# A change to a kernel

A Trainium2 kernel in Tile for eight cores. Each change is traced through the code before it is run; then its result is given, and at the end why.

## The inputs

From the reference program:

~~~python
kernel_name = 'mk_audio_tower_d1_tok_audfeat512_r4_ba0586'
~~~

The reference program's inputs, by name, type and shape, before any split over the cores:

~~~text
x: bfloat16 [16, 8008, 1]
L0_tok_W: bfloat16 [128, 64]
L0_tok_pos_embed: bfloat16 [1, 250, 128]
L0_attn_A: bfloat16 [2, 128, 16]
L0_attn_D_skip: bfloat16 [2, 128]
L0_attn_WB: bfloat16 [2, 128, 16]
L0_attn_bB: bfloat16 [2, 16]
L0_attn_WC: bfloat16 [2, 128, 16]
L0_attn_bC: bfloat16 [2, 16]
L0_attn_Wdt: bfloat16 [2, 128, 128]
L0_attn_bdt: bfloat16 [2, 128]
L0_attn_Wlin: bfloat16 [2, 128, 128]
L0_attn_blin: bfloat16 [2, 128]
L0_attn_Wdec: bfloat16 [128, 128]
L0_attn_bdec: bfloat16 [128]
L0_ffn_Wr: bfloat16 [128, 8]
L0_ffn_br: bfloat16 [8]
L0_ffn_W1: bfloat16 [8, 128, 512]
L0_ffn_b1: bfloat16 [8, 512]
L0_ffn_W2: bfloat16 [8, 512, 128]
L0_ffn_b2: bfloat16 [8, 128]
~~~

## The kernel

This version passes the check below.

~~~python
from concourse import mybir, bass
from concourse.masks import make_identity
from concourse.mybir import AluOpType as ALU, ActivationFunctionType as ACT
BF = mybir.dt.bfloat16
HF = mybir.dt.float16
F32 = mybir.dt.float32
L = 249
P = 125
LP = 2 * P
D, N, E, FF = 128, 16, 8, 512
NG = 16
XL = 8008
def input_shard_spec():
    return {"x": (("core_a", "core_b", "hbm"), None, None)}
def kernel(tc, ins, outs):
    nc = tc.nc
    out = outs[0]
    V, S, G, T = nc.vector, nc.scalar, nc.gpsimd, nc.tensor
    x, pos = ins["x"], ins["L0_tok_pos_embed"]
    def dram(t, offset, ap):
        a = t[tuple(slice(None) for _ in t.shape)]
        return bass.AP(a.tensor, offset, ap)
    with tc.sbuf_pool(name="const", bufs=1) as cp, tc.sbuf_pool(name="work", bufs=1) as wp, \
            tc.psum_pool(name="ps", bufs=1) as pp, tc.tile_pool(name="dr", bufs=1, space=bass.MemoryType.DRAM) as dp:
        def ct(shape, dt, name):
            return cp.tile(shape, dt, name=name)
        bufs_of = {"A": 2, "E": 2, "O": 1, "G": 1, "H": 1, "X": 1}
        def bank(shape, tag, name):
            return pp.tile(shape, F32, name=name, tag=tag, bufs=bufs_of[tag])
        S.preload_act_table_set("natural_log_exp_and_others")
        xr = ct([P, 2, 2, 64], BF, "xr")
        post = ct([P, 2, D], BF, "post")
        wtok = ct([D, 64], BF, "wtok")
        ident = ct([128, 128], BF, "ident")
        make_identity(nc, ident[:])
        wdt = ct([D, 2, D], BF, "wdt")
        wlin = ct([D, 2, D], BF, "wlin")
        wb = ct([D, 2, N], BF, "wb")
        wc = ct([D, 2, N], BF, "wc")
        at = ct([D, 2, N], BF, "at")
        wdec = ct([D, D], BF, "wdec")
        vr = ct([10, 128], BF, "vr")
        w1 = ct([D, E, FF], BF, "w1")
        w1z = ct([D, E, FF], BF, "w1z")
        w1p = ct([D, E, FF], HF, "w1p")
        w2 = ct([128, E, 4, D], BF, "w2")
        b2r = ct([E, D], BF, "b2r")
        wr = ct([D, E], BF, "wr")
        wrz = ct([D, E], BF, "wrz")
        wrp = ct([D, E], HF, "wrp")
        bdr = ct([1, D], BF, "bdr")
        Q = nc.sync
        V.memset(xr[:, :, 1, :], 0.0)
        Q.dma_start(out=xr[:, :, 0, :], in_=dram(x, 0, [[64, P], [XL, 2], [1, 64]]))
        S.dma_start(out=wtok[:], in_=ins["L0_tok_W"][:, :])
        Q.dma_start(out=xr[:P - 1, :, 1, :], in_=dram(x, 32, [[64, P - 1], [XL, 2], [1, 64]]))
        S.dma_start(out=post[:], in_=pos[0, :, :].rearrange("(p q) d -> p q d", q=2))
        Q.dma_start(out=at[:], in_=ins["L0_attn_A"].rearrange("i k e -> k i e"))
        S.dma_start(out=wdt[:], in_=ins["L0_attn_Wdt"].rearrange("i k e -> k i e"))
        Q.dma_start(out=vr[2:4, :], in_=ins["L0_attn_bdt"][:, :])
        S.dma_start(out=wb[:], in_=ins["L0_attn_WB"].rearrange("i k e -> k i e"))
        Q.dma_start(out=vr[0:2, :], in_=ins["L0_attn_D_skip"][:, :])
        S.dma_start(out=wc[:], in_=ins["L0_attn_WC"].rearrange("i k e -> k i e"))
        Q.dma_start(out=vr[4:6, :], in_=ins["L0_attn_blin"][:, :])
        S.dma_start(out=vr[6:8, :].rearrange("p (j n) -> p j n", n=N), in_=dram(ins["L0_attn_bB"], 0, [[N, 2], [0, 8], [1, N]]))
        Q.dma_start(out=vr[8:10, :].rearrange("p (j n) -> p j n", n=N), in_=dram(ins["L0_attn_bC"], 0, [[N, 2], [0, 8], [1, N]]))
        def late_loads():
            Q.dma_start(out=wlin[:], in_=ins["L0_attn_Wlin"].rearrange("i k e -> k i e"))
            Q.dma_start(out=wdec[:], in_=ins["L0_attn_Wdec"][:, :])
            Q.dma_start(out=bdr[:], in_=dram(ins["L0_attn_bdec"], 0, [[D, 1], [1, D]]))
            Q.dma_start(out=b2r[:], in_=ins["L0_ffn_b2"][:, :])
            Q.dma_start(out=wr[:], in_=ins["L0_ffn_Wr"][:, :])
            Q.dma_start(out=wrz[:], in_=dram(ins["L0_ffn_Wr"], 0, [[0, D], [1, E]]))
            for e in range(0, E, 2):
                Q.dma_start(out=w1[:, e:e + 2, :], in_=ins["L0_ffn_W1"][e:e + 2].rearrange("e d f -> d e f"))
                Q.dma_start(out=w1z[:, e:e + 2, :], in_=dram(ins["L0_ffn_W1"], e * D * FF, [[0, D], [D * FF, 2], [1, FF]]))
                Q.dma_start(out=w2[:, e:e + 2, :, :], in_=ins["L0_ffn_W2"][e:e + 2].rearrange("e (p c) d -> p e c d", c=4))
        s0 = ct([128, 128, N], BF, "s0")
        V.tensor_copy(s0[:], ident[:].unsqueeze(2).to_broadcast([128, 128, N]))
        ones = ct([1, 128], BF, "ones")
        G.memset(ones[:], 1.0)
        epst = ct([128, 1], F32, "epst")
        G.memset(epst[:], 1e-5)
        c30 = ct([128, 1], F32, "c30")
        G.memset(c30[:], 30.0)
        z = ct([128, 248], BF, "z")
        G.memset(z[:], 0.0)
        G.memset(z[:, 120:128], 1.0)
        G.affine_select(out=z[:, 120:128], in_=z[:, 120:128], compare_op=ALU.is_ge, fill=0.0, base=0,
                        pattern=[[-16, 8]], channel_multiplier=1)
        G.affine_select(out=z[:, 120:128], in_=z[:, 120:128], compare_op=ALU.is_ge, fill=0.0, base=15,
                        pattern=[[16, 8]], channel_multiplier=-1)
        NA = 4
        a_t = [ct([128, 4, L], F32, f"a{k}") for k in range(NA)]
        for k in range(NA):
            G.memset(a_t[k][:, :, 0:1], 0.0)
        yb = [[ct([128, LP], HF, f"yb{i}{b}") for b in range(2)] for i in range(2)]
        rb = [[ct([128, LP], HF, f"rb{i}{b}") for b in range(2)] for i in range(2)]
        xn2 = [ct([P, 2, D], HF, f"xn2{b}") for b in range(2)]
        for i in range(2):
            G.memset(xn2[i][:, :, 0:1], 1.0)
            for b in range(2):
                G.memset(rb[i][b][:, L:], 0.0)
        sela = ct([128, 2, 128, N], BF, "sela")
        wbrep = ct([D, 2, 8, N], BF, "wbrep")
        wcrep = ct([D, 2, 8, N], BF, "wcrep")
        cols = ct([128, 10], F32, "cols")
        nbdt = ct([128, 2], F32, "nbdt")
        dgd = ct([128, 2, 128], BF, "dgd")
        wf = ct([D, D], HF, "wf")
        brow = ct([1, D], HF, "brow")
        blb = ct([128, 1], BF, "blb")
        wlt = ct([D, D], BF, "wlt")
        wt = ct([64, D], BF, "wt")
        xt = ct([64, 2, 2, P], BF, "xt")
        def stats(h, n, tag):
            st = wp.tile([P, n, 6], F32, name="st" + tag)
            mv = wp.tile([P, n, 2], F32, name="mv" + tag)
            ln = wp.tile([P, n], F32, name="ln" + tag)
            rs = wp.tile([P, n], F32, name="rs" + tag)
            for q in range(n):
                V.bn_stats(st[:, q, :], h[:, q, :])
            for q in range(n):
                V.bn_aggr(mv[:, q, :], st[:, q, :])
            S.activation(ln[:], mv[:, :, 1], ACT.Ln, bias=epst[:P, 0:1])
            S.activation(rs[:], ln[:], ACT.Exp, scale=-0.5)
            return mv, rs
        def normalize(h, xn, mv, rs, lo):
            for q in range(2):
                V.tensor_scalar(xn[:, q, lo:], h[:, q, lo:], mv[:, q, 0:1], rs[:, q:q + 1], ALU.subtract, ALU.mult)
        def tok(h, b, first, close):
            for q in range(2):
                T.matmul(h[:, q, :], lhsT=xt[:, b, q, :], rhs=wt[:], start=(first and q == 0), stop=False, skip_group_check=True)
            T.matmul(h.rearrange("p q d -> p (q d)"), lhsT=ident[:P, :P], rhs=post[:].rearrange("p q d -> p (q d)"),
                     start=False, stop=close, skip_group_check=True)
        def untokens(ps, xn):
            v = ps.rearrange("d (p q) -> d q p", q=2)
            for q in range(2):
                T.matmul(v[:, q, :], lhsT=xn[:, q, :], rhs=ident[:P, :P], start=(q == 0), stop=(q == 1), skip_group_check=True)
        st_ = {}
        xn = [wp.tile([P, 2, D], HF, name=f"xn{b}") for b in range(2)]
        def tokens(b):
            px = bank([64, 2, P], "AE"[b], "px")
            for q in range(2):
                T.matmul(px[:, q, :], lhsT=xr[:, b, q, :], rhs=ident[:P, :P], start=(q == 0), stop=(q == 1), skip_group_check=True)
            V.tensor_copy(xt[:, b], px[:])
            h1 = bank([P, 2, D], "HX"[b], "h1")
            tok(h1[:], b, True, True)
            mv, rs = stats(h1, 2, f"t{b}")
            normalize(h1, xn[b], mv, rs, 0)
            py = bank([128, 512], "AE"[b], "py")
            untokens(py[:, :LP], xn[b])
            S.copy(yb[0][b][:], py[:, :LP])
        def pro_a(i, b):
            y = yb[i][b]
            if i == 1:
                pl = bank([128, 512], "G", "pl")
                T.matmul(pl[:, :LP], lhsT=wlin[:, 0, :], rhs=rb[0][b][:], start=True, stop=True)
                S.activation(y[:], pl[:, :LP], ACT.Identity, bias=cols[:, 4:5])
            yv = y[:, 0:L]
            pd = bank([128, 512], "G", "pd")
            T.matmul(pd[:, :L], lhsT=wdt[:, i, :], rhs=yv, start=True, stop=True)
            def t(name, dt):
                return wp.tile([128, L], dt, name=name, tag=name, bufs=2)
            rr, ee, ll = t("rr", F32), t("ee", F32), t("ll", F32)
            dt, u, bb, cb = t("dt", HF), t("u", HF), t("bb", HF), t("cb", HF)
            S.activation(rr[:], pd[:, :L], ACT.Relu, bias=nbdt[:, i:i + 1], scale=-1.0)
            S.activation(ee[:], rr[:], ACT.Exp, bias=c30[:, 0:1], scale=-1.0)
            S.activation(ll[:], ee[:], ACT.Ln, bias=1.0)
            st_[i, b] = (dt, u, bb, cb, yv, pd, ll)
        def pro_bc(i, b):
            dt, u, bb, cb, yv, pd, ll = st_[i, b]
            for wrep, dst, k, tag in ((wbrep, bb, 6, "X"), (wcrep, cb, 8, "X")):
                pbc = bank([128, 512], tag, "pbc")
                T.matmul(pbc[:, :L], lhsT=wrep[:, i].rearrange("k j n -> k (j n)"), rhs=yv, start=True, stop=True)
                S.activation(dst[:], pbc[:, :L], ACT.Identity, bias=cols[:, k + i:k + i + 1])
        def pro_b(i, b):
            dt, u, bb, cb, yv, pd, ll = st_[i, b]
            V.scalar_tensor_tensor(dt[:], pd[:, :L], cols[:, 2 + i:3 + i], ll[:], ALU.add, ALU.max)
            V.tensor_tensor(u[:], dt[:], yv, ALU.mult)
        uscr = [dp.tile([8, NG, L], HF, name=f"uscr{b}") for b in range(2)]
        def spread(b):
            u = st_[1, b][1]
            Q.dma_start(out=uscr[b][:].rearrange("j g l -> g j l"), in_=u[:])
            for s in range(1, 4):
                ue = wp.tile([128, 4, L], HF, name="ue", tag="ue", bufs=6)
                src = uscr[b][:]
                Q.dma_start(out=ue[:].rearrange("p g l -> p (g l)"), in_=bass.AP(src.tensor, src.offset + s * 4 * L, [[NG * L, 8], [0, N], [1, 4 * L]]))
                st_["ue", 8 + 4 * b + s] = ue
        def place(s):
            return s // 8, (s // 4) % 2, (s % 4) * 4
        def front(s):
            i, b, g0 = place(s)
            dt, u, bb, cb, yv, pd, ll = st_[i, b]
            if g0 == 0:
                po = bank([128, 512], "O", "po")
                st_["po", i, b] = po
            a = a_t[s % NA]
            st_["a", s] = a
            byd = ("ue", s) in st_
            if not byd:
                st_["ue", s] = wp.tile([128, 4, L], HF, name="ue", tag="ue", bufs=6)
            ue = st_["ue", s]
            for k in range(0, 4, 2):
                pa = bank([128, 512], "A", "pa")
                for m in range(2):
                    g = g0 + k + m
                    T.matmul(pa[:, m * L:m * L + L], lhsT=sela[:, i, g * 8:g * 8 + 8, :].rearrange("d j n -> d (j n)"), rhs=dt[:], start=(m == 0), stop=(m == 1), skip_group_check=True)
                S.activation(a[:, k:k + 2, 1:], pa[:, :2 * L].rearrange("p (g l) -> p g l", g=2)[:, :, 1:], ACT.Exp)
                if not byd:
                    pu = bank([128, 512], "E", "pu")
                    for m in range(2):
                        g = g0 + k + m
                        T.matmul(pu[:, m * L:m * L + L], lhsT=s0[:, g * 8:g * 8 + 8, :].rearrange("d j n -> d (j n)"), rhs=u[:], start=(m == 0), stop=(m == 1), skip_group_check=True)
                    S.copy(ue[:, k:k + 2, :], pu[:, :2 * L].rearrange("p (g l) -> p g l", g=2))
        def btmul(s, parts=1):
            i, b, g0 = place(s)
            bb = st_[i, b][2]
            bt = wp.tile([128, 4, L], HF, name="bt", tag="bt", bufs=3)
            st_["bt", s] = bt
            ng = 4 // parts
            for k in range(0, 4, ng):
                V.tensor_tensor(bt[:, k:k + ng], st_["ue", s][:, k:k + ng], bb[:].unsqueeze(1).to_broadcast([128, ng, L]), ALU.mult)
        def scan(s, parts=1):
            ht = wp.tile([128, 4, L], HF, name="ht", tag="ht", bufs=3)
            st_["ht", s] = ht
            ng = 4 // parts
            for k in range(0, 4, ng):
                V.tensor_tensor_scan(ht[:, k:k + ng].rearrange("p g c -> p (g c)"), st_["a", s][:, k:k + ng].rearrange("p g l -> p (g l)"),
                                     st_["bt", s][:, k:k + ng].rearrange("p g c -> p (g c)"), 0.0, ALU.mult, ALU.add)
        def cmul(s, eng=(None, None)):
            i, b, g0 = place(s)
            cb = st_[i, b][3]
            hc = wp.tile([128, 4, L], HF, name="hc", tag="hc", bufs=3)
            st_["hc", s] = hc
            for k in range(0, 4, 2):
                (eng[k // 2] or G).tensor_tensor(hc[:, k:k + 2, :], st_["ht", s][:, k:k + 2, :], cb[:].unsqueeze(1).to_broadcast([128, 2, L]), ALU.mult)
        def red(s):
            i, b, g0 = place(s)
            po = st_["po", i, b]
            if g0 == 0:
                T.matmul(po[:, :L], lhsT=dgd[:, i, :], rhs=st_[i, b][4], start=True, stop=False, skip_group_check=True)
            for k in range(4):
                g = g0 + k
                T.matmul(po[:, :L], lhsT=z[:, 120 - 8 * g:248 - 8 * g], rhs=st_["hc", s][:, k, :], start=False, stop=(g == NG - 1), skip_group_check=True)
        def epilogue(i, b):
            S.activation(rb[i][b][:, :L], st_["po", i, b][:, :L], ACT.Relu)
        def t2(b, shape, name, dt=F32):
            return wp.tile(shape, dt, name=f"{name}{b}")
        def head_h2(b):
            h2 = bank([P, 2, D], "HO"[b], "h2")
            st_["h2", b] = h2
            tok(h2[:], b, True, False)
            rv = rb[1][b][:].rearrange("d (p q) -> d q p", q=2)
            for q in range(2):
                T.matmul(h2[:, q, :], lhsT=ones[:, :P], rhs=brow[:], start=False, stop=False, skip_group_check=True)
                T.matmul(h2[:, q, :], lhsT=ones[:, :P], rhs=bdr[:], start=False, stop=False, skip_group_check=True)
                T.matmul(h2[:, q, :], lhsT=rv[:, q, :], rhs=wf[:], start=False, stop=(q == 1), skip_group_check=True)
        def head_stats(b):
            st_["ln", b] = stats(st_["h2", b], 2, f"m{b}")
        def head_norm(b):
            normalize(st_["h2", b], xn2[b], *st_["ln", b], 1)
        def head_xm(b):
            pq = bank([128, 512], "G", "pq")
            untokens(pq[:, :LP], xn2[b])
            xm = t2(b, [128, LP], "xm", HF)
            st_["xm", b] = xm
            S.copy(xm[:], pq[:, :LP])
        def router(b):
            xv = st_["xm", b][:].rearrange("d (p q) -> d q p", q=2)
            h2 = st_["h2", b]
            pr = bank([P, 2, E], "G", "pr")
            for q in range(2):
                T.matmul(pr[:, q, :], lhsT=xv[:, q, :], rhs=wrp[:], start=(q == 0), stop=(q == 1), skip_group_check=True)
            t = lambda shape, name, dt=F32: t2(b, shape, name, dt)
            lg, mx, ex, mk = t([P, 2, E], "lg"), t([P, 2, 8], "mx"), t([P, 2, E], "ex"), t([P, 2, E], "mk")
            sm, cw, cwb = t([P, 2], "sm"), t([P, 2, E], "cw"), t([P, 2, E], "cwb", HF)
            V.tensor_copy(lg[:], pr[:])
            for q in range(2):
                V.max(mx[:, q, :], lg[:, q, :])
            V.tensor_tensor(ex[:], lg[:], mx[:, :, 0:1].to_broadcast([P, 2, E]), ALU.subtract)
            S.activation(ex[:], ex[:], ACT.Exp)
            V.tensor_tensor(mk[:], lg[:], mx[:, :, 1:2].to_broadcast([P, 2, E]), ALU.is_ge)
            V.reduce_sum(sm[:], ex[:], axis=mybir.AxisListType.X)
            V.reciprocal(sm[:], sm[:])
            V.tensor_tensor(mk[:], mk[:], sm[:].unsqueeze(2).to_broadcast([P, 2, E]), ALU.mult)
            V.tensor_tensor(cw[:], ex[:], mk[:], ALU.mult)
            V.tensor_copy(cwb[:], cw[:])
            pc = bank([E, 2, P], "G", "pc")
            cwt = t([E, 2, P], "cwt", HF)
            for q in range(2):
                T.matmul(pc[:, q, :], lhsT=cwb[:, q, :], rhs=ident[:P, :P], start=(q == 0), stop=(q == 1), skip_group_check=True)
            V.tensor_copy(cwt[:], pc[:])
            for q in range(2):
                T.matmul(h2[:, q, :], lhsT=cwt[:, q, :], rhs=b2r[:], start=False, stop=(q == 1), skip_group_check=True)
            acc = t([P, 2, D], "acc")
            S.copy(acc[:], h2[:])
            st_["m", b] = (cw, acc, t([P, 2, D], "mine", BF))
        def up(b, e, tags, dve=()):
            w1v = w1p[:, e, :].rearrange("d (p c) -> d c p", c=4)
            hh = wp.tile([128, 4, LP], HF, name="hh", tag="hh", bufs=10)
            st_["hh", b, e] = hh
            for c in range(0, 4, 2):
                k = e * 2 + c // 2
                ph = bank([128, 512], tags[k % len(tags)], "ph")
                for m in range(2):
                    T.matmul(ph[:, m * LP:m * LP + LP], lhsT=w1v[:, c + m, :], rhs=st_["xm", b][:], start=(m == 0), stop=(m == 1), skip_group_check=True)
                dst = hh[:, c:c + 2, :].rearrange("f c t -> f (c t)")
                if k % 5 in dve:
                    V.tensor_scalar(dst, ph[:, :2 * LP], 0.0, None, ALU.max)
                else:
                    S.activation(dst, ph[:, :2 * LP], ACT.Relu)
        def down(b, e, xtags):
            cw, acc, mine = st_["m", b]
            hh = st_["hh", b, e]
            pe = bank([P, 2, D], xtags[e % len(xtags)], "pe")
            for c in range(4):
                hv = hh[:, c, :].rearrange("f (p q) -> f q p", q=2)
                for q in range(2):
                    T.matmul(pe[:, q, :], lhsT=hv[:, q, :], rhs=w2[:, e, c, :], start=(c == 0 and q == 0), stop=(c == 3 and q == 1), skip_group_check=True)
            for q in range(2):
                dst = mine if e == E - 1 else acc
                V.scalar_tensor_tensor(dst[:, q, :], pe[:, q, :], cw[:, q, e:e + 1], acc[:, q, :], ALU.mult, ALU.add)
        every = [ct([P, 8, 2, D], BF, f"every{b}") for b in range(2)]
        def gather(b):
            mine = st_["m", b][2]
            with tc.collective(replica_groups=[list(range(8))], shared_outs=[every[b][:]], sems=1) as cc:
                (recv,) = cc.sems
                cc.remote_dma_broadcast_einops(every[b][:].rearrange("p r q d -> p r (q d)"), mine[:].rearrange("p q d -> p (q d)"), remote_sem=recv, repeat="R p f -> S p R f")
                cc.wait_inc(recv, 16, acquire=[every[b][:]])
            ob = out.rearrange("(r b) l d -> b r l d", b=2)[b]
            Q.dma_start(out=ob[:, 0:248, :].rearrange("r (p q) d -> p r (q d)", q=2),
                        in_=every[b][:P - 1].rearrange("p r q d -> p r (q d)"))
            S.dma_start(out=ob[:, 248:249, :].rearrange("r l d -> l r d"), in_=every[b][P - 1:P, :, 0, :])
        def weights_attn():
            V.tensor_copy(blb[:], cols[:, 5:6])
            pwl = bank([D, D], "X", "pwl")
            T.matmul(pwl[:], lhsT=wlin[:, 1, :], rhs=ident[:], start=True, stop=True)
            S.copy(wlt[:], pwl[:])
        def weights_dec():
            pwf = bank([D, D], "X", "pwf")
            T.matmul(pwf[:], lhsT=wlt[:], rhs=wdec[:], start=True, stop=True)
            pb = bank([1, D], "H", "pb")
            T.matmul(pb[:], lhsT=blb[:], rhs=wdec[:], start=True, stop=True)
            S.copy(wf[:], pwf[:])
            S.copy(brow[:], pb[:])
        def weights_router():
            G.tensor_tensor(wrp[:], wr[:], wrz[:], ALU.subtract)
            G.dma_start(out=wrp[0:1, :], in_=dram(ins["L0_ffn_br"], 0, [[E, 1], [1, E]]))
        def weights_up(e):
            G.tensor_tensor(w1p[:, e, :], w1[:, e, :], w1z[:, e, :], ALU.subtract)
            G.dma_start(out=w1p[0:1, e, :], in_=ins["L0_ffn_b1"][e:e + 1, :])
        EN = mybir.EngineType
        with tc.manual_schedule(engines={EN.PE, EN.DVE, EN.Activation, EN.Pool}):
            pw = bank([64, D], "G", "pw")
            T.matmul(pw[:], lhsT=wtok[:], rhs=ident[:], start=True, stop=True)
            S.copy(wt[:], pw[:])
            tokens(0)
            for wsrc, wdst in ((wb, wbrep), (wc, wcrep)):
                G.tensor_copy(wdst[:], wsrc[:].unsqueeze(2).to_broadcast([D, 2, 8, N]))
            pv = bank([128, 10], "O", "pv")
            T.matmul(pv[:], lhsT=vr[:], rhs=ident[:10, :10], start=True, stop=True)
            V.tensor_copy(cols[:], pv[:])
            V.tensor_scalar(nbdt[:], cols[:, 2:4], -1.0, 30.0, ALU.mult, ALU.add)
            pro_a(0, 0)
            V.tensor_tensor(sela[:, 0], s0[:], at[:, 0].unsqueeze(1).to_broadcast([128, 128, N]), ALU.mult)
            pro_b(0, 0)
            pro_bc(0, 0)
            for i in range(2):
                G.tensor_scalar(dgd[:, i, :], ident[:], cols[:, i:i + 1], None, ALU.mult)
            front(0)
            tokens(1)
            front(1)
            btmul(0, 2)
            for s in range(16):
                if s == 0:
                    pro_a(0, 1)
                if s == 1:
                    pro_b(0, 1)
                    pro_bc(0, 1)
                if s == 2:
                    weights_attn()
                if s == 3:
                    weights_dec()
                if s + 2 < 16:
                    front(s + 2)
                if s + 1 < 16:
                    btmul(s + 1)
                scan(s, 2 if s in (0, 15) else 1)
                cmul(s, (V, G) if s == 15 else (None, None))
                if s == 0:
                    G.tensor_tensor(sela[:, 1], s0[:], at[:, 1].unsqueeze(1).to_broadcast([128, 128, N]), ALU.mult)
                    late_loads()
                if s == 4:
                    weights_router()
                if 5 <= s <= 12:
                    weights_up(s - 5)
                if s > 0:
                    red(s - 1)
                if s in (4, 8, 12):
                    i, b, _ = place(s - 1)
                    epilogue(i, b)
                if s in (4, 8):
                    pro_a(1, s // 4 - 1)
                    pro_bc(1, s // 4 - 1)
                if s in (5, 9):
                    pro_b(1, s // 4 - 1)
                    spread(s // 4 - 1)
                if s == 12:
                    head_h2(0)
                    head_stats(0)
                if s == 13:
                    head_norm(0)
                    head_xm(0)
                    up(0, 0, "E")
                    up(0, 1, "E")
                if s == 14:
                    up(0, 2, "E")
                    up(0, 3, "E")
            red(15)
        epilogue(1, 1)
        head_h2(1)
        head_stats(1)
        head_norm(1)
        head_xm(1)
        router(0)
        for e in range(4, 8):
            up(0, e, "EA", (2, 4))
        router(1)
        for e in range(8):
            down(0, e, "XH")
            if e == 7:
                gather(0)
            up(1, e, "EA", (2, 4))
        for e in range(8):
            down(1, e, "XH")
        gather(1)
~~~

## The check

Each version is built for the chip and then run in the instruction-level simulator with its race detector on. The run must end, and the outputs must be finite and agree with the reference within bounds. A version can fail by a data race, a semaphore race, a deadlock, NaN or inf, wrong values, a read of memory that it has not written, or a refusal by the build. The simulator fills memory that was never written with NaN and refuses most reads of bytes that still belong to an earlier tile. Tile gives a tile its slot at its first write; tiles of one tag take their slots in the order in which the code first writes them, while other ready work may be reordered; a deadlock over slots is found when the kernel is built.

## Change 1, to the kernel above

~~~diff
--- before.py
+++ after.py
@@ -39,7 +39,8 @@
         wc = ct([D, 2, N], BF, "wc")
         at = ct([D, 2, N], BF, "at")
         wdec = ct([D, D], BF, "wdec")
-        vr = ct([10, 128], BF, "vr")
+        vb = ct([2, 128], BF, "vb")
+        vr = ct([8, 128], BF, "vr")
         w1 = ct([D, E, FF], BF, "w1")
         w1z = ct([D, E, FF], BF, "w1z")
         w1p = ct([D, E, FF], HF, "w1p")
@@ -50,39 +51,50 @@
         wrp = ct([D, E], HF, "wrp")
         bdr = ct([1, D], BF, "bdr")
         Q = nc.sync
-        V.memset(xr[:, :, 1, :], 0.0)
-        Q.dma_start(out=xr[:, :, 0, :], in_=dram(x, 0, [[64, P], [XL, 2], [1, 64]]))
-        S.dma_start(out=wtok[:], in_=ins["L0_tok_W"][:, :])
-        Q.dma_start(out=xr[:P - 1, :, 1, :], in_=dram(x, 32, [[64, P - 1], [XL, 2], [1, 64]]))
-        S.dma_start(out=post[:], in_=pos[0, :, :].rearrange("(p q) d -> p q d", q=2))
+        epst = ct([128, 1], F32, "epst")
+        V.memset(epst[:], 1e-5)
+        c30 = ct([128, 1], F32, "c30")
+        V.memset(c30[:], 30.0)
+        V.memset(xr[96:P, 1, 1, :], 0.0)
+        V.memset(w1z[0:1, :, :], 0.0)
+        V.memset(wrz[0:1, :], 0.0)
+        Q.dma_start(out=xr[:, 0, :, :], in_=dram(x, 0, [[64, P], [32, 2], [1, 64]]))
+        Q.dma_start(out=wtok[:], in_=ins["L0_tok_W"][:, :])
+        Q.dma_start(out=post[:], in_=pos[0, :, :].rearrange("(p q) d -> p q d", q=2))
+        Q.dma_start(out=vb[:], in_=ins["L0_attn_bdt"][:, :])
         Q.dma_start(out=at[:], in_=ins["L0_attn_A"].rearrange("i k e -> k i e"))
-        S.dma_start(out=wdt[:], in_=ins["L0_attn_Wdt"].rearrange("i k e -> k i e"))
-        Q.dma_start(out=vr[2:4, :], in_=ins["L0_attn_bdt"][:, :])
-        S.dma_start(out=wb[:], in_=ins["L0_attn_WB"].rearrange("i k e -> k i e"))
+        Q.dma_start(out=wdt[:], in_=ins["L0_attn_Wdt"].rearrange("i k e -> k i e"))
+        Q.dma_start(out=xr[:P - 1, 1, :, :], in_=dram(x, XL, [[64, P - 1], [32, 2], [1, 64]]))
+        Q.dma_start(out=wb[:], in_=ins["L0_attn_WB"].rearrange("i k e -> k i e"))
+        Q.dma_start(out=xr[P - 1:P, 1, 0, :], in_=dram(x, XL + 64 * (P - 1), [[64, 1], [1, 64]]))
+        Q.dma_start(out=wc[:], in_=ins["L0_attn_WC"].rearrange("i k e -> k i e"))
+        Q.dma_start(out=vr[4:6, :].rearrange("p (j n) -> p j n", n=N), in_=dram(ins["L0_attn_bB"], 0, [[N, 2], [0, 8], [1, N]]))
+        Q.dma_start(out=vr[6:8, :].rearrange("p (j n) -> p j n", n=N), in_=dram(ins["L0_attn_bC"], 0, [[N, 2], [0, 8], [1, N]]))
         Q.dma_start(out=vr[0:2, :], in_=ins["L0_attn_D_skip"][:, :])
-        S.dma_start(out=wc[:], in_=ins["L0_attn_WC"].rearrange("i k e -> k i e"))
-        Q.dma_start(out=vr[4:6, :], in_=ins["L0_attn_blin"][:, :])
-        S.dma_start(out=vr[6:8, :].rearrange("p (j n) -> p j n", n=N), in_=dram(ins["L0_attn_bB"], 0, [[N, 2], [0, 8], [1, N]]))
-        Q.dma_start(out=vr[8:10, :].rearrange("p (j n) -> p j n", n=N), in_=dram(ins["L0_attn_bC"], 0, [[N, 2], [0, 8], [1, N]]))
+        Q.dma_start(out=vr[2:4, :], in_=ins["L0_attn_blin"][:, :])
+        def load_up(e):
+            W = ins["L0_ffn_W1"]
+            Q.dma_start(out=w1[1:, e:e + 2, :], in_=dram(W, e * D * FF + FF, [[FF, D - 1], [D * FF, 2], [1, FF]]))
+            Q.dma_start(out=w1z[1:, e:e + 2, :], in_=dram(W, e * D * FF, [[0, D - 1], [D * FF, 2], [1, FF]]))
+        Q.dma_start(out=w1[0:1, :, :], in_=dram(ins["L0_ffn_b1"], 0, [[E * FF, 1], [1, E * FF]]))
+        load_up(0)
+        load_up(2)
         def late_loads():
             Q.dma_start(out=wlin[:], in_=ins["L0_attn_Wlin"].rearrange("i k e -> k i e"))
             Q.dma_start(out=wdec[:], in_=ins["L0_attn_Wdec"][:, :])
             Q.dma_start(out=bdr[:], in_=dram(ins["L0_attn_bdec"], 0, [[D, 1], [1, D]]))
+            load_up(4)
+            load_up(6)
+            Q.dma_start(out=wr[1:, :], in_=ins["L0_ffn_Wr"][1:, :])
+            Q.dma_start(out=wr[0:1, :], in_=dram(ins["L0_ffn_br"], 0, [[E, 1], [1, E]]))
+            Q.dma_start(out=wrz[1:, :], in_=dram(ins["L0_ffn_Wr"], 0, [[0, D - 1], [1, E]]))
             Q.dma_start(out=b2r[:], in_=ins["L0_ffn_b2"][:, :])
-            Q.dma_start(out=wr[:], in_=ins["L0_ffn_Wr"][:, :])
-            Q.dma_start(out=wrz[:], in_=dram(ins["L0_ffn_Wr"], 0, [[0, D], [1, E]]))
             for e in range(0, E, 2):
-                Q.dma_start(out=w1[:, e:e + 2, :], in_=ins["L0_ffn_W1"][e:e + 2].rearrange("e d f -> d e f"))
-                Q.dma_start(out=w1z[:, e:e + 2, :], in_=dram(ins["L0_ffn_W1"], e * D * FF, [[0, D], [D * FF, 2], [1, FF]]))
                 Q.dma_start(out=w2[:, e:e + 2, :, :], in_=ins["L0_ffn_W2"][e:e + 2].rearrange("e (p c) d -> p e c d", c=4))
         s0 = ct([128, 128, N], BF, "s0")
         V.tensor_copy(s0[:], ident[:].unsqueeze(2).to_broadcast([128, 128, N]))
         ones = ct([1, 128], BF, "ones")
         G.memset(ones[:], 1.0)
-        epst = ct([128, 1], F32, "epst")
-        G.memset(epst[:], 1e-5)
-        c30 = ct([128, 1], F32, "c30")
-        G.memset(c30[:], 30.0)
         z = ct([128, 248], BF, "z")
         G.memset(z[:], 0.0)
         G.memset(z[:, 120:128], 1.0)
@@ -104,7 +116,8 @@
         sela = ct([128, 2, 128, N], BF, "sela")
         wbrep = ct([D, 2, 8, N], BF, "wbrep")
         wcrep = ct([D, 2, 8, N], BF, "wcrep")
-        cols = ct([128, 10], F32, "cols")
+        cols = ct([128, 8], F32, "cols")
+        bdt = ct([128, 2], F32, "bdt")
         nbdt = ct([128, 2], F32, "nbdt")
         dgd = ct([128, 2, 128], BF, "dgd")
         wf = ct([D, D], HF, "wf")
@@ -116,15 +129,17 @@
         def stats(h, n, tag):
             st = wp.tile([P, n, 6], F32, name="st" + tag)
             mv = wp.tile([P, n, 2], F32, name="mv" + tag)
-            ln = wp.tile([P, n], F32, name="ln" + tag)
-            rs = wp.tile([P, n], F32, name="rs" + tag)
             for q in range(n):
                 V.bn_stats(st[:, q, :], h[:, q, :])
             for q in range(n):
                 V.bn_aggr(mv[:, q, :], st[:, q, :])
+            return mv
+        def rstd(mv, n, tag):
+            ln = wp.tile([P, n], F32, name="ln" + tag)
+            rs = wp.tile([P, n], F32, name="rs" + tag)
             S.activation(ln[:], mv[:, :, 1], ACT.Ln, bias=epst[:P, 0:1])
             S.activation(rs[:], ln[:], ACT.Exp, scale=-0.5)
-            return mv, rs
+            return rs
         def normalize(h, xn, mv, rs, lo):
             for q in range(2):
                 V.tensor_scalar(xn[:, q, lo:], h[:, q, lo:], mv[:, q, 0:1], rs[:, q:q + 1], ALU.subtract, ALU.mult)
@@ -139,15 +154,18 @@
                 T.matmul(v[:, q, :], lhsT=xn[:, q, :], rhs=ident[:P, :P], start=(q == 0), stop=(q == 1), skip_group_check=True)
         st_ = {}
         xn = [wp.tile([P, 2, D], HF, name=f"xn{b}") for b in range(2)]
-        def tokens(b):
+        def tokens_x(b):
             px = bank([64, 2, P], "AE"[b], "px")
             for q in range(2):
                 T.matmul(px[:, q, :], lhsT=xr[:, b, q, :], rhs=ident[:P, :P], start=(q == 0), stop=(q == 1), skip_group_check=True)
             V.tensor_copy(xt[:, b], px[:])
+        def tokens_h(b):
             h1 = bank([P, 2, D], "HX"[b], "h1")
             tok(h1[:], b, True, True)
-            mv, rs = stats(h1, 2, f"t{b}")
-            normalize(h1, xn[b], mv, rs, 0)
+            st_["h1", b] = h1
+        def tokens_n(b):
+            normalize(st_["h1", b], xn[b], st_["mv", b], st_["rs", b], 0)
+        def tokens_y(b):
             py = bank([128, 512], "AE"[b], "py")
             untokens(py[:, :LP], xn[b])
             S.copy(yb[0][b][:], py[:, :LP])
@@ -156,7 +174,7 @@
             if i == 1:
                 pl = bank([128, 512], "G", "pl")
                 T.matmul(pl[:, :LP], lhsT=wlin[:, 0, :], rhs=rb[0][b][:], start=True, stop=True)
-                S.activation(y[:], pl[:, :LP], ACT.Identity, bias=cols[:, 4:5])
+                S.activation(y[:], pl[:, :LP], ACT.Identity, bias=cols[:, 2:3])
             yv = y[:, 0:L]
             pd = bank([128, 512], "G", "pd")
             T.matmul(pd[:, :L], lhsT=wdt[:, i, :], rhs=yv, start=True, stop=True)
@@ -168,40 +186,41 @@
             S.activation(ee[:], rr[:], ACT.Exp, bias=c30[:, 0:1], scale=-1.0)
             S.activation(ll[:], ee[:], ACT.Ln, bias=1.0)
             st_[i, b] = (dt, u, bb, cb, yv, pd, ll)
-        def pro_bc(i, b):
+        def pro_bc(i, b, k0=0, k1=2):
             dt, u, bb, cb, yv, pd, ll = st_[i, b]
-            for wrep, dst, k, tag in ((wbrep, bb, 6, "X"), (wcrep, cb, 8, "X")):
-                pbc = bank([128, 512], tag, "pbc")
+            for wrep, dst, k, tag in ((wbrep, bb, 4, "X"), (wcrep, cb, 6, "X"))[k0:k1]:
+                pbc = bank([128, 512], "H" if (i, b) == (0, 0) else tag, "pbc")
                 T.matmul(pbc[:, :L], lhsT=wrep[:, i].rearrange("k j n -> k (j n)"), rhs=yv, start=True, stop=True)
                 S.activation(dst[:], pbc[:, :L], ACT.Identity, bias=cols[:, k + i:k + i + 1])
         def pro_b(i, b):
             dt, u, bb, cb, yv, pd, ll = st_[i, b]
-            V.scalar_tensor_tensor(dt[:], pd[:, :L], cols[:, 2 + i:3 + i], ll[:], ALU.add, ALU.max)
+            V.scalar_tensor_tensor(dt[:], pd[:, :L], bdt[:, i:i + 1], ll[:], ALU.add, ALU.max)
             V.tensor_tensor(u[:], dt[:], yv, ALU.mult)
-        uscr = [dp.tile([8, NG, L], HF, name=f"uscr{b}") for b in range(2)]
-        def spread(b):
-            u = st_[1, b][1]
-            Q.dma_start(out=uscr[b][:].rearrange("j g l -> g j l"), in_=u[:])
-            for s in range(1, 4):
-                ue = wp.tile([128, 4, L], HF, name="ue", tag="ue", bufs=6)
-                src = uscr[b][:]
+        uscr = [[dp.tile([8, NG, L], HF, name=f"uscr{i}{b}") for b in range(2)] for i in range(2)]
+        def spread(i, b, first):
+            u = st_[i, b][1]
+            src = uscr[i][b][:]
+            Q.dma_start(out=src.rearrange("j g l -> g j l"), in_=u[:])
+            for s in range(first, 4):
+                ue = wp.tile([128, 4, L], HF, name="ue", tag="ue", bufs=8)
                 Q.dma_start(out=ue[:].rearrange("p g l -> p (g l)"), in_=bass.AP(src.tensor, src.offset + s * 4 * L, [[NG * L, 8], [0, N], [1, 4 * L]]))
-                st_["ue", 8 + 4 * b + s] = ue
+                st_["ue", 8 * i + 4 * b + s] = ue
         def place(s):
             return s // 8, (s // 4) % 2, (s % 4) * 4
-        def front(s):
+        def front(s, ks=(0, 2)):
             i, b, g0 = place(s)
             dt, u, bb, cb, yv, pd, ll = st_[i, b]
-            if g0 == 0:
+            if g0 == 0 and ks[0] == 0:
                 po = bank([128, 512], "O", "po")
                 st_["po", i, b] = po
             a = a_t[s % NA]
             st_["a", s] = a
-            byd = ("ue", s) in st_
-            if not byd:
-                st_["ue", s] = wp.tile([128, 4, L], HF, name="ue", tag="ue", bufs=6)
+            byd = ("ue", s) in st_ and ("pu", s) not in st_
+            if not byd and ks[0] == 0:
+                st_["ue", s] = wp.tile([128, 4, L], HF, name="ue", tag="ue", bufs=8)
+                st_["pu", s] = True
             ue = st_["ue", s]
-            for k in range(0, 4, 2):
+            for k in ks:
                 pa = bank([128, 512], "A", "pa")
                 for m in range(2):
                     g = g0 + k + m
@@ -222,7 +241,7 @@
             for k in range(0, 4, ng):
                 V.tensor_tensor(bt[:, k:k + ng], st_["ue", s][:, k:k + ng], bb[:].unsqueeze(1).to_broadcast([128, ng, L]), ALU.mult)
         def scan(s, parts=1):
-            ht = wp.tile([128, 4, L], HF, name="ht", tag="ht", bufs=3)
+            ht = wp.tile([128, 4, L], HF, name="ht", tag="ht", bufs=4)
             st_["ht", s] = ht
             ng = 4 // parts
             for k in range(0, 4, ng):
@@ -231,7 +250,7 @@
         def cmul(s, eng=(None, None)):
             i, b, g0 = place(s)
             cb = st_[i, b][3]
-            hc = wp.tile([128, 4, L], HF, name="hc", tag="hc", bufs=3)
+            hc = wp.tile([128, 4, L], HF, name="hc", tag="hc", bufs=4)
             st_["hc", s] = hc
             for k in range(0, 4, 2):
                 (eng[k // 2] or G).tensor_tensor(hc[:, k:k + 2, :], st_["ht", s][:, k:k + 2, :], cb[:].unsqueeze(1).to_broadcast([128, 2, L]), ALU.mult)
@@ -257,9 +276,10 @@
                 T.matmul(h2[:, q, :], lhsT=ones[:, :P], rhs=bdr[:], start=False, stop=False, skip_group_check=True)
                 T.matmul(h2[:, q, :], lhsT=rv[:, q, :], rhs=wf[:], start=False, stop=(q == 1), skip_group_check=True)
         def head_stats(b):
-            st_["ln", b] = stats(st_["h2", b], 2, f"m{b}")
+            st_["mv2", b] = stats(st_["h2", b], 2, f"m{b}")
+            st_["rs2", b] = rstd(st_["mv2", b], 2, f"m{b}")
         def head_norm(b):
-            normalize(st_["h2", b], xn2[b], *st_["ln", b], 1)
+            normalize(st_["h2", b], xn2[b], st_["mv2", b], st_["rs2", b], 1)
         def head_xm(b):
             pq = bank([128, 512], "G", "pq")
             untokens(pq[:, :LP], xn2[b])
@@ -333,7 +353,7 @@
                         in_=every[b][:P - 1].rearrange("p r q d -> p r (q d)"))
             S.dma_start(out=ob[:, 248:249, :].rearrange("r l d -> l r d"), in_=every[b][P - 1:P, :, 0, :])
         def weights_attn():
-            V.tensor_copy(blb[:], cols[:, 5:6])
+            V.tensor_copy(blb[:], cols[:, 3:4])
             pwl = bank([D, D], "X", "pwl")
             T.matmul(pwl[:], lhsT=wlin[:, 1, :], rhs=ident[:], start=True, stop=True)
             S.copy(wlt[:], pwl[:])
@@ -346,37 +366,59 @@
             S.copy(brow[:], pb[:])
         def weights_router():
             G.tensor_tensor(wrp[:], wr[:], wrz[:], ALU.subtract)
-            G.dma_start(out=wrp[0:1, :], in_=dram(ins["L0_ffn_br"], 0, [[E, 1], [1, E]]))
         def weights_up(e):
             G.tensor_tensor(w1p[:, e, :], w1[:, e, :], w1z[:, e, :], ALU.subtract)
-            G.dma_start(out=w1p[0:1, e, :], in_=ins["L0_ffn_b1"][e:e + 1, :])
+        def sel(i, g):
+            V.tensor_tensor(sela[:, i, g * 8:g * 8 + 32], s0[:, g * 8:g * 8 + 32], at[:, i].unsqueeze(1).to_broadcast([128, 32, N]), ALU.mult)
         EN = mybir.EngineType
         with tc.manual_schedule(engines={EN.PE, EN.DVE, EN.Activation, EN.Pool}):
+            tokens_x(0)
             pw = bank([64, D], "G", "pw")
             T.matmul(pw[:], lhsT=wtok[:], rhs=ident[:], start=True, stop=True)
             S.copy(wt[:], pw[:])
-            tokens(0)
+            tokens_h(0)
+            st_["mv", 0] = stats(st_["h1", 0], 2, "t0")
+            st_["rs", 0] = rstd(st_["mv", 0], 2, "t0")
+            pvb = bank([128, 2], "O", "pvb")
+            T.matmul(pvb[:], lhsT=vb[:], rhs=ident[:2, :2], start=True, stop=True)
+            tokens_n(0)
+            tokens_y(0)
+            V.tensor_copy(bdt[:], pvb[:])
+            V.tensor_scalar(nbdt[:], bdt[:], -1.0, 30.0, ALU.mult, ALU.add)
             for wsrc, wdst in ((wb, wbrep), (wc, wcrep)):
                 G.tensor_copy(wdst[:], wsrc[:].unsqueeze(2).to_broadcast([D, 2, 8, N]))
-            pv = bank([128, 10], "O", "pv")
-            T.matmul(pv[:], lhsT=vr[:], rhs=ident[:10, :10], start=True, stop=True)
+            sel(0, 0)
+            tokens_x(1)
+            pro_a(0, 0)
+            tokens_h(1)
+            pv = bank([128, 8], "O", "pv")
+            T.matmul(pv[:], lhsT=vr[:], rhs=ident[:8, :8], start=True, stop=True)
+            st_["mv", 1] = stats(st_["h1", 1], 2, "t1")
             V.tensor_copy(cols[:], pv[:])
-            V.tensor_scalar(nbdt[:], cols[:, 2:4], -1.0, 30.0, ALU.mult, ALU.add)
-            pro_a(0, 0)
-            V.tensor_tensor(sela[:, 0], s0[:], at[:, 0].unsqueeze(1).to_broadcast([128, 128, N]), ALU.mult)
             pro_b(0, 0)
-            pro_bc(0, 0)
             for i in range(2):
                 G.tensor_scalar(dgd[:, i, :], ident[:], cols[:, i:i + 1], None, ALU.mult)
-            front(0)
-            tokens(1)
+            front(0, (0,))
+            pro_bc(0, 0, 0, 1)
+            front(0, (2,))
+            spread(0, 0, 3)
+            late_loads()
+            pro_bc(0, 0, 1, 2)
+            st_["rs", 1] = rstd(st_["mv", 1], 2, "t1")
+            for g in (4, 8, 12):
+                sel(0, g)
+            for e in range(4):
+                weights_up(e)
             front(1)
             btmul(0, 2)
             for s in range(16):
                 if s == 0:
+                    tokens_n(1)
+                    tokens_y(1)
+                if s == 1:
                     pro_a(0, 1)
-                if s == 1:
                     pro_b(0, 1)
+                    spread(0, 1, 1)
                     pro_bc(0, 1)
                 if s == 2:
                     weights_attn()
@@ -388,42 +430,42 @@
                     btmul(s + 1)
                 scan(s, 2 if s in (0, 15) else 1)
                 cmul(s, (V, G) if s == 15 else (None, None))
-                if s == 0:
-                    G.tensor_tensor(sela[:, 1], s0[:], at[:, 1].unsqueeze(1).to_broadcast([128, 128, N]), ALU.mult)
-                    late_loads()
+                if 2 <= s <= 5:
+                    sel(1, 4 * (s - 2))
                 if s == 4:
                     weights_router()
-                if 5 <= s <= 12:
-                    weights_up(s - 5)
-                if s > 0:
+                if s in (3, 5, 7, 9):
+                    weights_up(4 + (s - 3) // 2)
+                if s > 1 and s % 4 != 1:
+                    red(s - 2)
+                if s in (4, 8, 12):
                     red(s - 1)
-                if s in (4, 8, 12):
                     i, b, _ = place(s - 1)
                     epilogue(i, b)
                 if s in (4, 8):
                     pro_a(1, s // 4 - 1)
-                    pro_bc(1, s // 4 - 1)
                 if s in (5, 9):
                     pro_b(1, s // 4 - 1)
-                    spread(s // 4 - 1)
-                if s == 12:
+                    spread(1, s // 4 - 1, 1)
+                    pro_bc(1, s // 4 - 1)
+                if s == 13:
                     head_h2(0)
                     head_stats(0)
-                if s == 13:
+                if s == 14:
                     head_norm(0)
                     head_xm(0)
-                    up(0, 0, "E")
-                    up(0, 1, "E")
-                if s == 14:
-                    up(0, 2, "E")
-                    up(0, 3, "E")
+                    up(0, 0, "EA")
+                    up(0, 1, "EA")
+                    up(0, 2, "EA")
+                    up(0, 3, "EA")
+            red(14)
             red(15)
         epilogue(1, 1)
+        router(0)
         head_h2(1)
         head_stats(1)
         head_norm(1)
         head_xm(1)
-        router(0)
         for e in range(4, 8):
             up(0, e, "EA", (2, 4))
         router(1)
~~~

### Trace

1. Hunks, in order.
 - `vr` shrinks to [8,128], and a new `vb` [2,128] takes `bdt`.
 - The loads move from two queues to `Q`. `epst` and `c30` are set by `V`. `xr` is loaded per sample, and only `xr[96:P,1,1]` is zeroed.
 - `w1`, `w1z`, `wr` and `wrz` get row 0 separately (bias, zero). `load_up` is new.
 - `cols` shrinks to [128,8], with new `bdt` and new column numbers.
 - `stats` is split by `rstd`; `tokens` is split into four.
 - `pro_bc` takes a range, and uses bank H for (0,0).
 - `uscr` becomes 2x2; `spread(i,b,first)`; `ue` bufs 8; `ht` and `hc` bufs 4.
 - `front` takes `ks`, with a `"pu"` marker.
 - The bias DMAs into `w1p` and `wrp` go. `sel` builds `sela` in quarters.
 - The prelude is reordered; `red` lags by two; head and `router(0)` move.

2. Loads of `x`. For sample 0, `dram(x, 0, [[64, P], [32, 2], [1, 64]])` reaches at most 64*124+32+63 = 8031, past XL = 8008. Is that out of bounds? The core's `x` holds two samples at stride XL, so 8008..8031 are the start of sample 1: finite and inside the tensor. They land only in token 2*124+1 = 249, a padding token. `yv = y[:, 0:L]` stops at 249 columns, normalization is per token, and the output takes tokens 0..247 plus `every[b][P - 1:P, :, 0, :]` = token 248. Token 249 enters sums over tokens only with weight 0, in the matmuls with `ident`. It does no harm.

3. Sample 1. Rows 0..123 come from one DMA. Row 124 q=0 comes from `XL + 64 * (P - 1)`, last element 7999 of its sample. Row 124 q=1 comes from the memset of partitions 96..124. All bytes of `xr` have a writer. The memset overlaps the later DMA in rows 96..123 of q=1; both go through tile `xr`, so Tile orders them. The memset covers 29 partitions from 96, inside one quadrant.

4. `w1`: `dram(W, e * D * FF + FF, [[FF, D - 1], [D * FF, 2], [1, FF]])` starts at row d=1 and fills [127,2,512], matching `w1[1:, e:e + 2, :]`. Row 0 is `b1`, 4096 elements, with output shape [1,8,512] against [1,4096]. Could the build refuse that? The retained `ue` DMA already pairs [128, 4L] with an AP of [8,16,4L], so differing shapes with equal element counts can be accepted. Row 0 of `w1z` is zero, so `w1p[0]` = b1 - 0, the value the removed DMA delivered. Rows 1.. subtract row 0 as before. `wr`/`wrz` follow the same pattern. Descriptors: 127 partitions may sit on one engine, yet 254 runs of 1 KiB are far below the 65,535 limit the Trainium skill gives on its DMA page.

5. Columns. `vr` rows 0:2 are D_skip, 2:4 blin, 4:6 bB, 6:8 bC. Readers: `cols[:, i:i + 1]` for `dgd`; `cols[:, 2:3]` for layer 0 blin; `cols[:, 3:4]` for `blb`; k = 4 and 6 in `pro_bc`. All agree. `bdt` comes from `pvb`, copied before `nbdt`, which `pro_a(0, 0)` reads later. `ident[:8, :8]` and `ident[:2, :2]` match the contraction sizes.

6. PSUM banks in the prelude. X holds `h1` of sample 1 from `tokens_h(1)` to `tokens_n(1)` at s=0; does `pro_bc(0, 0)` need X in between? It takes H, free after `tokens_n(0)`. The next X use is `pro_bc(0, 1)` at s=1. O: `pvb` is copied before `pv` is written, and `pv` before `po` is first written. G: `pw`, then `pd` held until `pro_b(0, 0)`, with no other G tile between. A and E: `px`, `py`, then `pa` and `pu`, each released by an earlier line. Every wait points backwards in code order, so the fixed engine orders form no cycle.

7. `front(0, (0,))` creates `ue` 0, sets `"pu"` and makes `po`. `front(0, (2,))` finds both keys, so `byd` is False, and it fills groups 2 and 3. `front(3)` finds `ue` 3 from `spread(0, 0, 3)` without `"pu"`, so `byd` is True. `sel(0,0)` covers rows 0..31, groups 0..3, all that `front(0)` reads; `sel(0,4)`, `sel(0,8)` and `sel(0,12)` precede `front(1)`. For layer 1, quarters are built at s=2..5, and `front(8)` runs at s=6.

8. `ue` slots by first write: 0,3,1,2,5,6,7,4, exactly eight. The ninth, 9 at s=5, follows `btmul` of 0..6. 8 comes at s=6, then 13..15 at s=9 and 12 at s=10; the older tiles are read by then. DRAM scratch: each `uscr[i][b]` is written once, then read through the same tensor, so Tile orders the two DMAs by the tile.

9. Recycled prologue tiles (bufs 2): `dt` (1,0) at s=5 replaces (0,0), last read by `front(3)` at s=1. `bb` was last read by `btmul(3)` at s=2, and `cb` by `cmul(3)` at s=3. At s=9, `cb` (0,1) was last read by `cmul(7)` at s=7. `pd` in G lives from s=4 to s=5 with no G user between. `pro_bc(1,0)` at s=5 precedes `btmul(8)` at s=7.

10. `red` trips: s=2: 0; s=3: 1; s=4: 2,3; s=5: none; s=6: 4; s=7: 5; s=8: 6,7; s=9: none; s=10: 8; s=11: 9; s=12: 10,11; s=13: none; s=14: 12; s=15: 13; then 14,15. Each occurs once, in order, before its epilogue. `po` of (0,1) is first written by `red(4)`, after the epilogue at s=4. `hc` with four slots: `cmul(5)` needs `hc` 1, read at s=3; `cmul(15)` needs 11, read at s=12. `ht` is read by `cmul` of the same trip. `a_t[(s+2)%4]` was last read by `scan(s-2)`.

11. Weights: `weights_up(0..3)` follow `load_up(0)` and `load_up(2)`; experts 4..7 at s=3,5,7,9 follow `late_loads`, as do `weights_router` at s=4 and `weights_attn` at s=2. `up(0, 0..3)` at s=14 come after all of them. Their A and E banks are no longer needed by `front`, whose last call is at s=13.

12. Tail. `head_h2(0)` at s=13 needs `rb[1][0]`, written by the epilogue at s=12, and `wf`, `brow` from s=3. Bank H is then untouched until `router(0)` adds `b2r` without `start`. The Trainium skill's PSUM page says such a matmul adds where the written bit is set; no `start` hits H between, so it accumulates. G order is `pr`, `pc`, then `pq` of sample 1: each released by its copy.

13. SBUF, with rounding: constants about 82,900 bytes and work about 76,300, near 159,000 of about 212,900. It fits.

14. No step leaves a fault. The riskiest access is the overrunning sample-0 load; it closes on `yv = y[:, 0:L]` and the outputs that omit token 249. Next is the delayed `red`, closed by `bufs=4` and the double `red` at s=4, 8, 12. The forecast is a pass, with remaining doubt on builder rules for the reshaped bias DMA.

Verdict before the run: it passes the check (chance of passing: 88 in 100).

### Result

The version passed the check.

## Why change 1 passed

A near version deadlocked:

~~~text
concourse.bass_interp.DeadlockException: Deadlock detected!
Tile pbc_290 (needed by I-291, InstMatmult from kernel.py::193) is waiting for a slot of tag 'X' of pool 'ps' (bufs=1); all of that tag's slots are held by h1_263.
If the tiles on a line above must be live at the same time, raise bufs= for their tag or give some of them another tag.
Core 0, ins I-292, InstActivation from kernel.py::194 deadlocked waiting for instruction I-291, InstMatmult from kernel.py::193 to complete in instruction I-292
Core 0, ins I-294, InstMatmult from kernel.py::227 deadlocked waiting for instruction I-291, InstMatmult from kernel.py::193 to start in instruction I-294
[cut]
~~~

From that version to this one:

~~~diff
--- before.py
+++ after.py
@@ -190,5 +190,5 @@
             dt, u, bb, cb, yv, pd, ll = st_[i, b]
             for wrep, dst, k, tag in ((wbrep, bb, 4, "X"), (wcrep, cb, 6, "X"))[k0:k1]:
-                pbc = bank([128, 512], tag, "pbc")
+                pbc = bank([128, 512], "H" if (i, b) == (0, 0) else tag, "pbc")
                 T.matmul(pbc[:, :L], lhsT=wrep[:, i].rearrange("k j n -> k (j n)"), rhs=yv, start=True, stop=True)
                 S.activation(dst[:], pbc[:, :L], ACT.Identity, bias=cols[:, k + i:k + i + 1])
~~~

The riskiest place is the PSUM bank of tag "X", which `bufs_of` gives one slot. `tokens_h(1)` puts sample 1's `h1` there (`"HX"[b]`). The change splits `tokens` and moves `tokens_h(1)` ahead of both `pro_bc(0, 0, ...)` calls, where `tokens(1)` came after `pro_bc(0, 0)` before; `tokens_n(1)`, the last reader of that `h1`, comes only at `s == 0`, after both calls.

In the near version those calls took `tag`, which is "X". The message says `pbc_290` waits for X while `h1_263` holds it, and I-292, the activation that reads `pbc`, waits for I-291. Under `tc.manual_schedule` the Activation order is fixed: `st_["rs", 1] = rstd(...)` comes after that activation. `tokens_n(1)` needs `rs`, so `h1` cannot be released: a cycle. Its second half is read from the code; the part of the message printed here names only the wait, the holder and two instructions stuck behind the wait. I-294, a matmul that waits for I-291 to start, is likely the next one in PE order, in `front`.

The line `"H" if (i, b) == (0, 0) else tag` breaks the cycle. H held sample 0's `h1`, last read by `tokens_n(0)`, which comes before both calls. The second `pbc` waits only for the first one's activation. The next X tile is `pro_bc(0, 1)` at `s == 1`, after `tokens_n(1)`.

The rule, from the message: a tile waits while every slot of its tag is held.

On a chip. No chip run of this version is shown, and a pass in the simulator leaves that open.

The trace in hindsight. The forecast was right. Step 6 decided it: it asked whether `pro_bc(0, 0)` needs X while `h1` holds it, and closed that on H being free after `tokens_n(0)`. The near version's deadlock confirms it. Step 14 ranks the overrunning load of `x` first instead, although the slot question was the one that broke a near version. Step 6 is inexact on E: it lists `py` before `pu`, but sample 1's `py` comes at `s == 0`, after the `pu` tiles of `front(0)` and `front(1)`; each is still released by an earlier line, so the conclusion stands. The result settles the doubt about the reshaped bias DMA `w1[0:1, :, :]`: the build accepted it.

To carry over. When a change moves a PSUM tile's first write earlier or its last reader later under a fixed engine order, check each later tile of the same one-slot tag for a first write that comes before that reader and that the reader's own inputs wait behind.
